# A change to a kernel

A Trainium2 kernel in raw Bass for eight cores. Each change is traced through the code before it is run; then its result is given, and at the end why.

## The inputs

From the reference program:

~~~python
kernel_name = 'mk_prb_d1_jaxref_4096_2d658f'
~~~

The reference program's inputs, by name, type and shape, before any split over the cores:

~~~text
L0_attn_x: float32 [1, 8192, 4096]
L0_attn_Wq: float32 [4096, 4096]
L0_attn_Wk: float32 [128, 4096]
L0_attn_Wv: float32 [128, 4096]
L0_attn_Wo: float32 [4096, 4096]
L0_ffn_gate_q: int32 [4096, 11008]
L0_ffn_gate_s: float32 [32, 11008]
L0_ffn_up_q: int32 [4096, 11008]
L0_ffn_up_s: float32 [32, 11008]
L0_ffn_down_q: int32 [11008, 4096]
L0_ffn_down_s: float32 [86, 4096]
~~~

## The kernel

This version passes the check below.

~~~python
import contextlib
import math
import numpy as np
import ml_dtypes
import concourse.bass as bass
import concourse.mybir as mybir
from concourse.bass_utils import run_bass_kernel_spmd
F32 = mybir.dt.float32
BF16 = mybir.dt.bfloat16
I32 = mybir.dt.int32
I16 = mybir.dt.int16
AF = mybir.ActivationFunctionType
ALU = mybir.AluOpType
NCORE = 8
S = 8192
D = 4096
NH = 32
DH = 128
NJ = 32
TOWN = 1024
THALO = 1536
NIC = 86
NHS = 8
NTC = 8
SCALE = 1.0 / math.sqrt(DH)
EPS = 1e-5
BF16NP = ml_dtypes.bfloat16
ENGS = ("sync", "gpsimd", "tensor", "vector", "scalar")
NYA = 32
NYB = 32
NYC = NIC - NYA - NYB
_kept = iter(range(NYA + NYB))
_streamed = iter(range(NYA + NYB, NIC))
ORD = [next(_streamed) if n % 4 == 3 or n == NIC - 1 else next(_kept)
       for n in range(NIC)]
FEAT = (32 * np.arange(128)[None, :] + np.arange(NJ)[:, None]).reshape(-1)
SEG = [0] * 42 + [1] * 42 + [2] * 2
def _hidden_rows():
    rows = np.zeros((NIC, 128), np.int64)
    group = np.zeros((3, 128), np.int64)
    group[:, 0:86] = np.arange(86)
    m = np.arange(42)
    group[0, 86:], group[1, 86:] = 2 * m, 2 * m + 1
    group[2, 86:] = np.where(m < 21, 84, 85)
    for n, ic in enumerate(ORD):
        rows[ic, 0:86] = 128 * np.arange(86) + n
        if n < 84:
            rows[ic, 86:] = 128 * group[SEG[n], 86:] + 86 + n % 42
        else:
            rows[ic, 86:] = 128 * group[2, 86:] + 86 + 2 * (m % 21) + n - 84
    return rows, group
QBLK = [(0, 1), (0, 2), (0, 3), (1, 4), (2, 4), (3, 4)]
SGROUPS = [
    [(0, 0, 256), (1, 0, 256), (2, 0, 512), (3, 0, 512)],
    [(4, 0, 768), (5, 0, 768)],
    [(6, 256, 768), (7, 256, 768)],
    [(8, 512, 512), (9, 512, 512), (10, 768, 256), (11, 768, 256)],
]
VW = 130
class Sem:
    def __init__(self, stack, nc, name):
        self.h = stack.enter_context(nc.semaphore(name))
        self.v = 0
class Prog:
    def __init__(self):
        self.items = {e: [] for e in ENGS}
        self.passed = {e: {} for e in ENGS}
    def op(self, eng, emit, waits=(), sem=None, n=1):
        need = []
        for s, v in waits:
            if v > self.passed[eng].get(s, 0):
                self.passed[eng][s] = v
                need.append((s.h, v))
        tok = None
        if sem is not None:
            sem.v += n
            tok = (sem, sem.v)
        self.items[eng].append((need, emit, sem, n))
        return tok
    def run(self, nc):
        def replay(obj, recs):
            for need, emit, sem, n in recs:
                for h, v in need:
                    obj.wait_ge(h, v)
                ins = emit(obj)
                if sem is not None:
                    ins.then_inc(sem.h, n)
        with nc.Block() as blk:
            for e in ENGS:
                recs = self.items[e]
                if recs:
                    (blk.sync if e == "sync" else
                     blk.gpsimd if e == "gpsimd" else
                     blk.tensor if e == "tensor" else
                     blk.vector if e == "vector" else
                     blk.scalar)(lambda obj, recs=recs: replay(obj, recs))
def build_nc():
    nc = bass.Bass("TRN2", target_bir_lowering=False)
    def din(name, shape, dt):
        return nc.dram_tensor(name, shape, dt, kind="ExternalInput").ap()
    t_xs = din("xs", [12, 128, D], F32)
    t_wk = din("wkt", [128, D], F32)
    t_wv = din("wvt", [128, D], F32)
    t_wq = din("wqt", [NH, 128, D], F32)
    t_wo = din("wot", [NHS, 128, NJ * 512], F32)
    t_gq = din("gqt", [NIC, 128, D], I32)
    t_uq = din("uqt", [NIC, 128, D], I32)
    t_dq = din("dqt", [NHS, 128, NIC * 512], I32)
    t_su = din("sut", [22, 128, 1024], F32)
    t_sdn = din("sdt", [NHS, 3, 128, 512], F32)
    t_c1 = din("c1", [128, 2 * TOWN + 32], BF16)
    t_c2 = din("c2", [128, 2 * 512 + 24], BF16)
    t_ident = din("ident", [128, 128], BF16)
    t_y = nc.dram_tensor("y", [NTC, 128, D], F32, kind="ExternalOutput").ap()
    t_xa = nc.dram_tensor("xa", [NTC, 128, D], F32, kind="Internal").ap()
    t_ysp = nc.dram_tensor("ysp", [NIC - NYA, 128, TOWN], BF16,
                           kind="Internal").ap()
    BASE = 16512
    A_WR = BASE
    A_XNT = A_WR + 32768
    A_R1 = A_XNT + 65536
    A_R2 = A_R1 + 65536
    def sb(name, shape, dt, off):
        return nc.alloc_sbuf_tensor_at(name, shape, dt, offset=off)
    wr = [sb(f"wr{i}", [128, 2048], BF16, A_WR + 4096 * i) for i in range(8)]
    xnt = sb("xnt", [128, NJ * TOWN], BF16, A_XNT)
    yb = sb("yb", [128, NYB * TOWN], BF16, A_XNT)
    NXS = 4
    xst = [sb(f"xst{i}", [128, D], F32, A_R1 + 16384 * i)
           for i in range(NXS)]
    xnb = [sb(f"xnb{i}", [128, D], BF16, A_R1 + 16384 * i)
           for i in range(NXS)]
    at = sb("at", [128, NH * TOWN], BF16, A_R1)
    ya = sb("ya", [128, NYA * TOWN], BF16, A_R1)
    o = A_R2
    c1 = sb("c1_sb", [128, 2 * TOWN + 32], BF16, o); o += 4160
    cosq, sinq = c1[:, 0:TOWN], c1[:, TOWN:2 * TOWN]
    blend = c1[:, 2 * TOWN:2 * TOWN + 32].bitcast(F32)
    ident = sb("ident_sb", [128, 128], BF16, o); o += 256
    krt = sb("krt", [128, THALO], BF16, o); o += 3072
    vaug = sb("vaug", [128, 12 * VW], BF16, o); o += 3136
    A_QR = o
    qr = [sb(f"qr{i}", [128, TOWN], BF16, o + 2048 * i) for i in range(3)]
    o += 6144
    rt1 = sb("rt1", [128, 512], F32, o); o += 2048
    rt2 = sb("rt2", [128, 512], F32, o); o += 2048
    rs = [sb(f"rs{i}", [128, 6], F32, o + 32 * i) for i in range(2)]; o += 64
    dd = [sb(f"dd{i}", [128, 4], F32, o + 32 * i) for i in range(2)]; o += 64
    rc = [sb(f"rc{i}", [128, 4], F32, o + 32 * i) for i in range(2)]; o += 64
    ww = [sb(f"ww{i}", [128, 4], F32, o + 32 * i) for i in range(2)]; o += 64
    w12 = [sb(f"w12{i}", [128, 2], F32, o + 32 * i) for i in range(2)]
    o += 64
    ct = [sb(f"ct{i}", [128, 128], F32, o + 512 * i) for i in range(2)]
    o += 1024
    ac = [sb(f"ac{i}", [128, 256], BF16, o + 512 * i) for i in range(2)]
    o += 1024
    A_PT = o
    pt = [sb(f"pt{i}", [128, 6144], BF16, o + 12288 * i) for i in range(2)]
    o += 24576
    assert o <= 229344
    p = A_PT
    xnth = [sb("xnth0", [128, NJ * 256], BF16, p),
            sb("xnth1", [128, NJ * 256], BF16, A_R1)]
    p += 16384
    vt = sb("vt", [128, 512], BF16, p); p += 1024
    c2 = sb("c2_sb", [128, 2 * 512 + 24], BF16, p); p += 2112
    cosh, sinh, vm = c2[:, 0:512], c2[:, 512:1024], c2[:, 1024:1048]
    epst = sb("epst", [128, 1], F32, p); p += 32
    bst = [sb(f"bst{i}", [128, 48], F32, p + 192 * i) for i in range(2)]
    p += 384
    mv = [sb(f"mv{i}", [128, 2], F32, p + 32 * i) for i in range(2)]; p += 64
    sd = [sb(f"sd{i}", [128, 1], F32, p + 32 * i) for i in range(2)]; p += 64
    rstd = [sb(f"rstd{i}", [128, 1], F32, p + 32 * i) for i in range(2)]
    p += 64
    nmr = [sb(f"nmr{i}", [128, 1], F32, p + 32 * i) for i in range(2)]
    p += 64
    assert p <= A_PT + 24576
    NXO = 8
    xo = [sb(f"xo{i}", [128, 512], F32,
             A_PT + 2048 * i if i < 6 else A_QR + 2048 * (i - 6))
          for i in range(NXO)]
    su = [sb(f"su{i}", [128, 1024], F32, A_R2 + 4096 * i) for i in range(2)]
    f = A_QR + 4096
    sdn = [sb(f"sdn{i}", [128, 512], F32, f + 2048 * i) for i in range(3)]
    f += 2048 * 3
    assert A_R2 + 8192 + 2048 <= A_QR and f + 2048 <= A_PT
    NYT = 3
    f2 = A_PT + 12288
    sg = [sb(f"sg{i}", [128, TOWN], F32, f2 + 4096 * i) for i in range(2)]
    f2 += 8192
    yt = [sb(f"yt{i}", [128, TOWN], BF16,
             f2 + 2048 * i if i < 2 else f) for i in range(NYT)]
    assert f2 + 4096 <= A_PT + 24576
    NYR = 7
    yc = [sb(f"yc{i}", [128, TOWN], BF16,
             A_R2 + 8192 if i == 0 else
             A_R2 + 2048 * (i - 1) if i < 5 else
             A_PT + 12288 + 2048 * (i - 5)) for i in range(NYR)]
    st = contextlib.ExitStack()
    with st:
        ps = st.enter_context(nc.psum_tensor("ps", [128, 4096], F32))
        def bank(i):
            return ps[:, i * 512:(i + 1) * 512]
        def bankbf(i):
            return bank(i).bitcast(BF16)
        def sem(name):
            return Sem(st, nc, name)
        s_pe, s_dve, s_act = sem("s_pe"), sem("s_dve"), sem("s_act")
        s_x = [sem(f"s_x{i}") for i in range(NXS)]
        s_c1 = sem("s_c1")
        s_c2 = sem("s_c2")
        s_id = sem("s_id")
        s_xp = [sem(f"s_xp{i}") for i in range(3)]
        s_w = [sem(f"s_w{i}") for i in range(8)]
        s_su = [sem(f"s_su{i}") for i in range(2)]
        s_sd = [sem(f"s_sd{i}") for i in range(3)]
        s_xo = [sem(f"s_xo{i}") for i in range(NXO)]
        s_yt = [sem(f"s_yt{i}") for i in range(NYT)]
        s_yb = [sem(f"s_yb{i}") for i in range(4)]
        s_yc = [sem(f"s_yc{i}") for i in range(NYR)]
        P = Prog()
        def pe(emit, waits=(), inc=True):
            return P.op("tensor", emit, waits, s_pe if inc else None)
        def dve(emit, waits=()):
            return P.op("vector", emit, waits, s_dve)
        def act(emit, waits=()):
            return P.op("scalar", emit, waits, s_act)
        def dma(eng, out, in_, waits, sm):
            return P.op(eng, lambda e: e.dma_start(out, in_), waits, sm, 16)
        bank_free = [[] for _ in range(8)]
        halves = []
        for src in (t_wk, t_wv):
            halves += [(src[:, c:c + 2048], 2048) for c in (0, 2048)]
        for h in range(NH):
            halves += [(t_wq[h][:, c:c + 2048], 2048)
                       for c in (0, 2048)]
        H_Q = 4
        H_O = len(halves)
        for hs in range(NHS):
            halves += [(t_wo[hs][:, c:c + 2048], 2048)
                       for c in range(0, NJ * 512, 2048)]
        H_G = len(halves)
        for ic in range(NIC):
            for src in (t_gq, t_uq):
                halves += [(src[ic][:, c:c + 2048], 2048)
                           for c in (0, 2048)]
        H_D = len(halves)
        for hs in range(NHS):
            for i0 in range(0, NIC, 4):
                n = 512 * min(4, NIC - i0)
                halves.append((t_dq[hs][:, i0 * 512:i0 * 512 + n], n))
        NHALF = len(halves)
        NPH = (NIC + 3) // 4
        w_landed = {}
        w_ready = {}
        su_landed = {}
        sd_landed = {}
        def w_load(i, waits=()):
            src, n = halves[i]
            sl = i % 8
            dst = wr[sl][:, 0:n]
            if i >= H_G:
                dst = dst.bitcast(I16)
            w_landed[i] = dma("gpsimd", dst, src, waits, s_w[sl])
            if i < H_G:
                w_ready[i] = w_landed[i]
        def w_release(i, tok):
            if i + 8 < NHALF:
                w_load(i + 8, [tok])
        NG = 22
        def su_load(g, waits):
            if g < NG:
                su_landed[g] = dma("sync", su[g % 2][:, :], t_su[g], waits,
                                   s_su[g % 2])
        def sd_load(hs, seg, waits):
            if hs < NHS:
                sd_landed[(hs, seg)] = dma("sync", sdn[seg][:, :],
                                           t_sdn[hs, seg], waits, s_sd[seg])
        def dq_op(w, scale, waits):
            n, c = w.shape[-1], scale.shape[-1]
            w3 = w.rearrange("p (a c) -> p a c", c=c)
            s3 = scale.unsqueeze(1).broadcast_to([128, n // c, c])
            return dve(lambda v: v.scalar_tensor_tensor(
                w3, w.bitcast(I16).rearrange("p (a c) -> p a c", c=c), -8.0,
                s3, ALU.add, ALU.mult), waits)
        def dequant(i):
            if i < H_G or i >= NHALF or i in w_ready:
                return
            n = halves[i][1]
            w = wr[i % 8]
            if i < H_D:
                ic, which = (i - H_G) // 4, (i - H_G) // 2 % 2
                g, c = ic // 4, which * 512 + ic % 4 * 128
                w_ready[i] = dq_op(w[:, 0:n], su[g % 2][:, c:c + 128],
                                   [w_landed[i], su_landed[g]])
                if (i - H_G) % 16 == 15:
                    su_load(g + 2, [w_ready[i]])
                return
            hs, q = (i - H_D) // NPH, (i - H_D) % NPH
            for seg in range(3):
                ps_ = [p for p in range(4 * q, 4 * q + n // 512)
                       if SEG[p] == seg]
                if not ps_:
                    continue
                a, b = ps_[0] - 4 * q, ps_[-1] + 1 - 4 * q
                w_ready[i] = dq_op(w[:, a * 512:b * 512], sdn[seg][:, :],
                                   [w_landed[i], sd_landed[(hs, seg)]])
                if ps_[-1] == NIC - 1 or SEG[ps_[-1] + 1] != seg:
                    sd_load(hs + 1, seg, [w_ready[i]])
        XORD = [2, 3, 4, 5, 6, 7, 8, 9, 0, 1, 10, 11]
        x_landed = {}
        x_norm = {}
        def x_load(n):
            if n == 0:
                x_piece[:] = [dma("sync", xst[0][:, c * 1024:(c + 1) * 1024],
                                  t_xs[XORD[0]][:, c * 1024:(c + 1) * 1024],
                                  [], s_x[0] if c == 3 else s_xp[c])
                              for c in range(4)]
                x_landed[0] = x_piece[3]
                return
            waits = [x_tr[n - NXS]] if n >= NXS else []
            x_landed[n] = dma("sync", xst[n % NXS][:, :], t_xs[XORD[n]],
                              waits, s_x[n % NXS])
        x_piece = []
        id_landed = dma("scalar", ident[:, :], t_ident, [], s_id)
        for n in range(NXS):
            x_load(n)
        epst_set = dve(lambda v: v.memset(epst[:, :], EPS))
        xt_i = 0
        xt_evac = {}
        def tr_bank():
            nonlocal xt_i
            xt_i += 1
            return 4 + xt_i % 4
        def x_stats(n, between=()):
            x, p2 = xst[n % NXS], n % 2
            between = dict(between)
            for c in range(8):
                t = dve(lambda v, c=c: v.bn_stats(
                    bst[p2][:, c * 6:(c + 1) * 6],
                    x[:, c * 512:(c + 1) * 512]),
                    [x_piece[c // 2] if n == 0 else x_landed[n]])
                if c in between:
                    between[c]()
            x_stat[n] = dve(lambda v: v.bn_aggr(mv[p2][:, :], bst[p2][:, :]),
                            [t])
        x_stat = {}
        x_half = {}
        x_scale = {}
        def x_root(n):
            p2 = n % 2
            x_sd[n] = act(lambda s: s.activation(
                sd[p2][:, :], mv[p2][:, 1:2], AF.Sqrt, bias=epst[:, :],
                scale=1.0), [x_stat[n], epst_set])
        x_sd = {}
        def x_rstd(n):
            p2 = n % 2
            t = dve(lambda v: v.reciprocal(rstd[p2][:, :], sd[p2][:, :]),
                    [x_sd[n]])
            x_scale[n] = dve(lambda v: v.scalar_tensor_tensor(
                nmr[p2][:, :], mv[p2][:, 0:1], -1.0, rstd[p2][:, :],
                ALU.mult, ALU.mult), [t])
        def x_normal(n):
            x, p2 = xst[n % NXS], n % 2
            w = D // 2 if n in (0, 11) else D
            for c in range(0, D, w):
                x_norm[n] = act(lambda s, c=c: s.activation(
                    xnb[n % NXS][:, c:c + w], x[:, c:c + w], AF.Identity,
                    bias=nmr[p2][:, :], scale=rstd[p2][:, :]),
                    [x_scale[n]] + ([x_norm[n]] if c else []))
                x_half[(n, c // 2048)] = x_norm[n]
        def x_turn(n):
            for jb in range(4):
                b = tr_bank()
                def tr(t, jb=jb, b=b):
                    for k in range(8):
                        j = jb * 8 + k
                        ins = t.transpose(
                            bankbf(b)[:, k * 128:(k + 1) * 128],
                            xnb[n % NXS][:, j * 128:(j + 1) * 128],
                            ident[:, :])
                    return ins
                t_tr = pe(tr, [x_half.get((n, jb // 2), x_norm[n]),
                               id_landed] + bank_free[b])
                turned[(n, jb)] = b, t_tr
            x_tr[n] = t_tr
            if n + NXS < 12:
                x_load(n + NXS)
        turned = {}
        def x_copy(n, eng, *jbs):
            ti = XORD[n]
            if 2 <= ti < 10:
                dst, w, off = xnt, TOWN, (ti - 2) * 128
            else:
                dst, w, off = xnth[ti // 10], 256, (ti % 2) * 128
            d3 = dst[:, :].rearrange("p (j t) -> p j t", t=w)
            for jb in jbs:
                b, t_tr = turned[(n, jb)]
                oap = d3[:, jb * 8:(jb + 1) * 8, off:off + 128]
                iap = bankbf(b).rearrange("p (j t) -> p j t", t=128)
                if eng is act:
                    ev = act(lambda s, oap=oap, iap=iap: s.activation(
                        oap, iap, AF.Copy, bias=0.0, scale=1.0), [t_tr])
                else:
                    ev = dve(lambda v, oap=oap, iap=iap: v.tensor_copy(
                        oap, iap), [t_tr])
                bank_free[b] = [ev]
                xt_evac.setdefault(n, []).append(ev)
        x_tr = {}
        rt_free = []
        def rope_steps(dst, src, cos, sin, waits, done):
            n = src.shape[-1]
            dve(lambda v: v.tensor_tensor(rt1[:, 0:n], src, cos, ALU.mult),
                waits + rt_free)
            dve(lambda v: v.tensor_tensor(rt2[64:128, 0:n], src[0:64, :],
                                          sin[0:64, :], ALU.mult))
            yield
            t_src = dve(lambda v: v.tensor_tensor(
                rt2[0:64, 0:n], src[64:128, :], sin[64:128, :], ALU.mult))
            t = dve(lambda v: v.tensor_tensor(dst, rt1[:, 0:n], rt2[:, 0:n],
                                              ALU.add), [t_src])
            rt_free[:] = [t]
            done(t_src, t)
        k_ready = {}
        v_ready = []
        def kv_half(rhs, n, which, half, waits=(), b=None, c0=0):
            b = 2 + which if b is None else b
            i = 2 * which + half
            def mm(t):
                for j in range(half * 16, half * 16 + 16):
                    ins = t.matmul(
                        bank(b)[:, c0:c0 + n],
                        wr[i][:, (j % 16) * 128:(j % 16 + 1) * 128],
                        rhs(j), start=(j == 0), stop=(j == NJ - 1))
                return ins
            return pe(mm, list(waits) + [w_ready[i]]
                      + (bank_free[b] if half == 0 else []), inc=half == 1)
        def k_finish(t_k, n, kcol, cos, sin, c_landed, b=2):
            def done(t_src, t):
                bank_free[b] = [t_src]
                for kc in range(kcol // 128, (kcol + n) // 128):
                    k_ready[kc] = t
            return rope_steps(krt[:, kcol:kcol + n], bank(b)[:, 0:n], cos,
                              sin, [t_k, c_landed], done)
        def v_copy(t_v, n, b=3):
            nonlocal vt_full
            vt_full = act(lambda s: s.activation(
                vt[:, 0:n], bank(b)[:, 0:n], AF.Copy, bias=0.0, scale=1.0),
                [t_v] + v_tr)
            bank_free[b] = [vt_full]
        vt_full = None
        v_tr = []
        def v_finish(n, kcol):
            b = tr_bank()
            def vtr(te):
                for k in range(n // 128):
                    ins = te.transpose(bankbf(b)[:, k * 128:(k + 1) * 128],
                                       vt[:, k * 128:(k + 1) * 128],
                                       ident[:, :])
                return ins
            t_tr = pe(vtr, [vt_full] + bank_free[b])
            v_tr[:] = [t_tr]
            k0 = kcol // 128
            ev = act(lambda s: s.activation(
                vaug[:, :].rearrange("p (k n) -> p k n", n=VW)[
                    :, k0:k0 + n // 128, 0:128],
                bankbf(b)[:, 0:n].rearrange("p (k n) -> p k n", n=128),
                AF.Copy, bias=0.0, scale=1.0), [t_tr])
            bank_free[b] = [ev]
            v_ready.append(ev)
        q_tok = {}
        rope_tok = {}
        def q_part(h, g):
            ts, half = g // 2, g % 2
            i = H_Q + 2 * h + half
            def mm(t):
                for k in range(16):
                    j = half * 16 + k
                    ins = t.matmul(
                        bank(ts)[:, :], wr[i % 8][:, k * 128:(k + 1) * 128],
                        xnt[:, j * TOWN + ts * 512:j * TOWN + ts * 512 + 512],
                        start=(j == 0), stop=(j == NJ - 1))
                return ins
            t = pe(mm, [w_ready[i]] + xnt_ready[ts]
                   + (bank_free[ts] if half == 0 else []))
            if ts == 1:
                w_release(i, t)
            if half == 1:
                q_tok[(h, ts)] = t
        def q_rope(h, ts, part):
            c = ts * 512 + part * 256
            waits = [q_tok[(h, ts)], c1_landed]
            if (h - 3, 3) in sc_tok:
                waits.append(sc_tok[(h - 3, 3)])
            def done(t_src, t):
                bank_free[ts] = [t_src]
                rope_tok[(h, 2 * ts + part)] = t
            yield from rope_steps(
                qr[h % 3][:, c:c + 256],
                bank(ts)[:, part * 256:part * 256 + 256],
                cosq[:, c:c + 256], sinq[:, c:c + 256], waits, done)
        sc_tok = {}
        xnt_ready = {0: [], 1: []}
        def evacuated(n):
            return xt_evac[n]
        def own(ts):
            return lambda j: xnt[:, j * TOWN + ts * 512:
                                 j * TOWN + ts * 512 + 512]
        def halo(side):
            return lambda j: xnth[side][:, j * 256:j * 256 + 256]
        def rest(*steps):
            for st_ in steps:
                for _ in st_:
                    pass
        def kv_pair(which, pair, waits=()):
            c = pair * 256
            rhs = lambda j: xnt[:, j * TOWN + c:j * TOWN + c + 256]
            kv_half(rhs, 256, which, 0, waits, c0=c)
            return kv_half(rhs, 256, which, 1, c0=c)
        def step(n, at2=None, at4=None, at6=None):
            def scale():
                x_rstd(n - 1)
                x_normal(n - 1)
            def bank0():
                x_copy(n - 2, dve, 0)
            between = {1: scale, 2: at2, 3: bank0 if n in (6, 7, 8) else None,
                       4: at4, 6: at6}
            x_stats(n, {c: f for c, f in between.items() if f is not None})
            x_root(n)
            x_turn(n - 1)
            x_copy(n - 1, act, *((1, 2, 3) if n < 8 else (0, 1, 2, 3)))
        def both(r):
            return lambda: next(r, None), lambda: next(r, None)
        w_load(0, [x_landed[2]])
        w_load(1, [x_landed[2]])
        w_load(2, [x_landed[3]])
        w_load(3, [x_landed[3]])
        x_stats(0)
        x_root(0)
        x_rstd(0)
        x_normal(0)
        c1_landed = dma("scalar", c1[:, :], t_c1, [], s_c1)
        c2_landed = dma("scalar", c2[:, :], t_c2, [], s_c2)
        for n in (1, 2, 3):
            x_stats(n)
            x_root(n)
            x_turn(n - 1)
            x_copy(n - 1, dve, 0)
            x_rstd(n)
            x_normal(n)
            x_copy(n - 1, act, 1, 2, 3)
        kv_pair(0, 0, evacuated(1))
        x_turn(3)
        x_stats(4, {3: lambda: x_copy(3, dve, 0)})
        x_copy(3, act, 1, 2, 3)
        x_root(4)
        kv_pair(1, 0)
        xnt_ready[0] = evacuated(3)
        t_k = kv_pair(0, 1, xnt_ready[0])
        step(5)
        w_load(4, [x_landed[5]])
        w_load(5, [x_landed[5]])
        t_v = kv_pair(1, 1)
        step(6)
        rope = k_finish(t_k, 512, 256, cosq[:, 0:512], sinq[:, 0:512],
                        c1_landed)
        step(7, None, *both(rope))
        rest(rope)
        q_part(0, 0)
        v_copy(t_v, 512)
        step(8)
        w_load(6, [x_landed[10]])
        w_load(7, [x_landed[10]])
        v_finish(512, 256)
        q_part(0, 1)
        rope = q_rope(0, 0, 0)
        step(9, None, *both(rope))
        rest(rope)
        xnt_ready[1] = evacuated(7)
        kv_half(own(1), 512, 0, 0, xnt_ready[1])
        t_k = kv_half(own(1), 512, 0, 1)
        rope = q_rope(0, 0, 1)
        step(10, None, *both(rope))
        rest(rope)
        kv_half(own(1), 512, 1, 0)
        t_v = kv_half(own(1), 512, 1, 1)
        rope = k_finish(t_k, 512, 768, cosq[:, 512:1024],
                        sinq[:, 512:1024], c1_landed)
        step(11, None, *both(rope))
        x_rstd(11)
        x_normal(11)
        rest(rope)
        v_copy(t_v, 512)
        kv_half(halo(0), 256, 0, 0, evacuated(9))
        t_k = kv_half(halo(0), 256, 0, 1)
        v_finish(512, 768)
        x_turn(11)
        x_copy(11, act, 1, 3)
        x_copy(11, dve, 0, 2)
        kv_half(halo(0), 256, 1, 0)
        t_v = kv_half(halo(0), 256, 1, 1)
        v_copy(t_v, 256)
        pt_free = {0: [t_v], 1: []}
        rest(k_finish(t_k, 256, 0, cosh[:, 0:256], sinh[:, 0:256],
                      c2_landed))
        q_part(0, 2)
        v_finish(256, 0)
        q_part(0, 3)
        rest(q_rope(0, 1, 0), q_rope(0, 1, 1))
        v_ready.append(dve(lambda v: v.tensor_copy(
            vaug[:, :].rearrange("p (k n) -> p k n", n=VW)[:, :, 128:130],
            vm.rearrange("p (k n) -> p k n", n=2)), [c2_landed]))
        PTOFF = []
        c0 = 0
        for grp in SGROUPS:
            for kc, q0, n in grp:
                PTOFF.append((c0, q0))
                c0 += n
        sg_tok = {}
        av_tok = {}
        comb = {}
        at_ready = {}
        def scores(h, g):
            def mm(t):
                col = 0
                for kc, q0, n in SGROUPS[g]:
                    d0 = 0
                    while d0 < n:
                        m = min(n - d0, 512 - (col + d0) % 512)
                        ins = t.matmul(
                            ps[:, 1024 + col + d0:1024 + col + d0 + m],
                            krt[:, kc * 128:(kc + 1) * 128],
                            qr[h % 3][:, q0 + d0:q0 + d0 + m],
                            start=True, stop=True)
                        d0 += m
                    col += n
                return ins
            last_q = max(q0 + n for _, q0, n in SGROUPS[g])
            t = pe(mm, [rope_tok[(h, p)] for p in range(last_q // 256)]
                   + [k_ready[kc] for kc, _, _ in SGROUPS[g]]
                   + bank_free[2] + bank_free[3] + bank_free[4])
            sc_tok[(h, g)] = t
            if g == 0 and h >= 2:
                pt_free[h % 2] = [av_tok[(h - 2, 3)]]
            t = act(lambda s: s.activation(
                pt[h % 2][:, g * 1536:(g + 1) * 1536], ps[:, 1024:2560],
                AF.Sigmoid, bias=0.0, scale=SCALE), [t] + pt_free[h % 2])
            sg_tok[(h, g)] = t
            for b in (2, 3, 4):
                bank_free[b] = [t]
        def av(h, b, between):
            def mm(t):
                for qi in range(2):
                    qc = 2 * b + qi
                    for part in range(3):
                        for k2 in range(2):
                            kc = 2 * (b + part) + k2
                            off, q0 = PTOFF[kc]
                            ins = t.matmul(
                                ps[:, (5 + qi) * 512 + part * VW:
                                   (5 + qi) * 512 + part * VW + VW],
                                pt[h % 2][:, off + qc * 128 - q0:
                                          off + qc * 128 - q0 + 128],
                                vaug[:, kc * VW:(kc + 1) * VW],
                                start=(k2 == 0), stop=(k2 == 1))
                return ins
            t = pe(mm, [sg_tok[(h, 3)]] + v_ready + bank_free[5]
                   + bank_free[6])
            av_tok[(h, b)] = t
            p2 = b % 2
            r = ps[:, 2560 + 128:]
            sums = bass.AP(r.tensor, r.offset,
                           [r.ap[0], [512, 2], [VW, 2], [VW, 2]])
            v3 = lambda x: x[:, :].rearrange("p (c t) -> p c t", t=2)
            t = dve(lambda v: v.tensor_reduce(
                v3(dd[p2]), sums, mybir.AxisListType.X, ALU.add), [t])
            t = dve(lambda v: v.reciprocal(rc[p2][:, :], dd[p2][:, :]), [t])
            t_w = dve(lambda v: v.tensor_tensor(
                ww[p2][:, :], rc[p2][:, :], blend[:, 4 * b:4 * b + 4],
                ALU.mult), [t])
            dve(lambda v: v.tensor_reduce(
                w12[p2][:, :], v3(ww[p2]), mybir.AxisListType.X, ALU.add),
                [t_w])
            ap = lambda qi, part: ps[:, (5 + qi) * 512 + part * VW:
                                     (5 + qi) * 512 + part * VW + 128]
            for qi in range(2):
                t_c = act(lambda s, qi=qi: s.activation(
                    ct[qi][:, :], ap(qi, 0), AF.Identity, bias=0.0,
                    scale=ww[p2][:, 2 * qi:2 * qi + 1]), [t_w])
            next(between, None)
            t1 = (s_dve, s_dve.v)
            for qi in range(2):
                dve(lambda v, qi=qi: v.scalar_tensor_tensor(
                    ct[qi][:, :], ap(qi, 1), w12[p2][:, qi:qi + 1],
                    ct[qi][:, :], ALU.mult, ALU.add), [t1, t_c])
            t2 = (s_dve, s_dve.v)
            tr = [tr_tok[(h, b - 2)]] if b >= 2 else (
                [tr_tok[(h - 1, b + 2)]] if h else [])
            for qi in range(2):
                t = dve(lambda v, qi=qi: v.scalar_tensor_tensor(
                    ac[p2][:, qi * 128:(qi + 1) * 128], ap(qi, 2),
                    ww[p2][:, 2 * qi + 1:2 * qi + 2], ct[qi][:, :],
                    ALU.mult, ALU.add), [t2] + tr)
            bank_free[5] = [t]
            bank_free[6] = [t]
            comb[(h, b)] = t
            for _ in between:
                pass
        tr_tok = {}
        def av_tr(h, b):
            def mm(t):
                for qi in range(2):
                    qc = 2 * b + qi
                    ins = t.transpose(bankbf(7)[:, qc * 128:(qc + 1) * 128],
                                      ac[b % 2][:, qi * 128:(qi + 1) * 128],
                                      ident[:, :])
                return ins
            tr_tok[(h, b)] = pe(mm, [comb[(h, b)]]
                                + (bank_free[7] if b == 0 else []))
            if b == 3:
                t = act(lambda s: s.activation(
                    at[:, h * TOWN:(h + 1) * TOWN], bankbf(7), AF.Copy,
                    bias=0.0, scale=1.0), [tr_tok[(h, b)]])
                bank_free[7] = [t]
                at_ready[h] = t
        NFK = 28
        def o_fill(tc, k0, k1):
            def mm(t):
                for k in range(k0, k1):
                    i = H_O + k // 4
                    ins = t.matmul(
                        bank(tc), at[:, k * TOWN + tc * 128:
                                     k * TOWN + tc * 128 + 128],
                        wr[i % 8][:, k % 4 * 512:k % 4 * 512 + 512],
                        start=(k == 0), stop=False)
                return ins
            pe(mm, [w_ready[H_O + k // 4] for k in range(k0, k1)]
               + [at_ready[k1 - 1]] + (bank_free[tc] if k0 == 0 else []),
               inc=False)
        def ropes(h, g):
            if g == 4:
                h, g = h + 1, 0
            if g < 2 and 0 < h < NH:
                return q_rope(h, 1, g)
            if g >= 2 and h + 1 < NH:
                return q_rope(h + 1, 0, g - 2)
            return iter(())
        fills = {}
        for tc in range(2):
            for n in range(2):
                fills[(NH - 1, 2 * tc + n)] = [
                    (tc, n * NFK // 2, (n + 1) * NFK // 2)]
        for g in range(4):
            fills[(NH, g)] = [(2 + g, 0, NFK * 3 // 4)] if g < 3 else [
                (2 + n, NFK * 3 // 4, NFK) for n in range(3)]
        xo_tok = {}
        xo_landed = {}
        def xo_load(src, hs, extra=(), eng="scalar"):
            for tc in range(NTC):
                xo_landed[tc] = dma(
                    eng, xo[tc][:, :],
                    src[tc][:, hs * 512:(hs + 1) * 512],
                    xo_tok[tc] + list(extra), s_xo[tc])
        scores(0, 0)
        q_part(1, 0)
        scores(0, 1)
        kv_half(halo(1), 256, 0, 0, evacuated(11), 5)
        t_k = kv_half(halo(1), 256, 0, 1, b=5)
        rest(k_finish(t_k, 256, 1280, cosh[:, 256:512], sinh[:, 256:512],
                      c2_landed, 5))
        scores(0, 2)
        kv_half(halo(1), 256, 1, 0, b=6)
        t_v = kv_half(halo(1), 256, 1, 1, b=6)
        v_copy(t_v, 256, 6)
        for i in range(4):
            w_release(i, t_k if i < 2 else t_v)
        q_part(1, 1)
        v_finish(256, 1280)
        scores(0, 3)
        rest(ropes(0, 2))
        q_part(1, 2)
        rest(ropes(0, 3))
        q_part(1, 3)
        rest(ropes(0, 4))
        pt_free[1] = [t_k, t_v, v_ready[-1], k_ready[11], v_ready[0]]
        for h in range(1, NH + 1):
            if h == NH:
                xo_tok.update({tc: [av_tok[(NH - 2, 3)], sc_tok[(NH - 1, 3)]]
                               for tc in range(NTC)})
                xo_load(t_xs[2:10], 0, eng="sync")
            for g in range(4):
                if h < NH:
                    scores(h, g)
                if h + 1 < NH:
                    q_part(h + 1, g)
                for fill in fills.get((h, g), []):
                    o_fill(*fill)
                av(h - 1, g, ropes(h, g + 1))
                if g >= 1:
                    av_tr(h - 1, g - 1)
                elif h >= 2:
                    av_tr(h - 2, 3)
        attn_done = [av_tok[(NH - 1, 3)], comb[(NH - 1, 3)],
                     sg_tok[(NH - 1, 3)]]
        def xo_evac(dst, hs):
            for tc in range(NTC):
                t = dve(lambda v, tc=tc: v.tensor_tensor(
                    xo[tc][:, :], bank(tc), xo[tc][:, :], ALU.add),
                    [xo_landed[tc], pass_tok[(hs, tc)]])
                bank_free[tc] = [t]
                xo_tok[tc] = [dma("scalar",
                                  dst[tc][:, hs * 512:(hs + 1) * 512],
                                  xo[tc][:, :], [t], s_xo[tc])]
        pass_tok = {}
        for tc in range(5):
            o_fill(tc, NFK, NH - 1)
        av_tr(NH - 1, 3)
        def pass_half(hs, i, ks, nk, lhs, lwaits, tcs=range(NTC)):
            for tc in tcs:
                first, last = ks[0] == 0, ks[-1] == nk - 1
                def mm(t, tc=tc):
                    for k in ks:
                        ins = t.matmul(
                            bank(tc), lhs(k, tc),
                            wr[i % 8][:, k % 4 * 512:k % 4 * 512 + 512],
                            start=(k == 0), stop=(k == nk - 1))
                    return ins
                t = pe(mm, [w_ready[i]] + lwaits
                       + (bank_free[tc] if first else []),
                       inc=last or tc == NTC - 1)
                if last:
                    pass_tok[(hs, tc)] = t
            if tcs[-1] == NTC - 1:
                w_release(i, t)
            return t
        r2_free = attn_done + [at_ready[NH - 1]]
        def at_lhs(k, tc):
            return at[:, k * TOWN + tc * 128:k * TOWN + tc * 128 + 128]
        for hs in range(NHS):
            for q in range(8):
                i = H_O + hs * 8 + q
                for d2 in range(4, 6):
                    dequant(i + d2)
                ks = list(range(4 * q, 4 * q + 4))
                lw = [at_ready[ks[-1]]] if hs == 0 else []
                if hs == 0 and q == 7:
                    pass_half(hs, i, [NH - 1], NJ, at_lhs, lw, range(5))
                t_o = pass_half(hs, i, ks, NJ, at_lhs, lw,
                                range(5, NTC) if hs == 0 else range(NTC))
            xo_evac(t_xa, hs)
            if hs + 1 < NHS:
                xo_load(t_xs[2:10], hs + 1)
            if hs == 0:
                for g in range(2):
                    su_load(g, r2_free + [t_o])
                for seg in range(3):
                    sd_load(0, seg, r2_free + [t_o])
        o_read = t_o
        xa_stored = [x for tk in xo_tok.values() for x in tk]
        y_tok = {}
        ysp_stored = {}
        yt_free = {i: [] for i in range(NYT)}
        pend = None
        yc_landed = {}
        yc_n = 0
        def yc_load():
            nonlocal yc_n
            n = yc_n
            if n >= NHS * NYC:
                return
            yc_n += 1
            sl, ic = n % NYR, NYA + NYB + n % NYC
            yc_landed[n] = dma("sync", yc[sl][:, :], t_ysp[ic - NYA],
                               yc_free[sl] + [ysp_stored[ic]], s_yc[sl])
        for ic in range(NIC):
            par = ic % 2
            for which in range(2):
                i0 = H_G + ic * 4 + which * 2
                dequant(i0 + 4)
                dequant(i0 + 5)
                if which == 0 and pend is not None:
                    pic, sl, toks = pend
                    ysp_stored[pic] = dma("sync", t_ysp[pic - NYA],
                                          yt[sl][:, :], toks, s_yt[sl])
                    yt_free[sl] = [ysp_stored[pic]]
                    pend = None
                if which == 0 and ic == NIC - 1:
                    su_read = w_ready[H_D - 1]
                    yc_free = {n: r2_free if n == 0 else
                               [su_read] if n < 5 else
                               [y_tok[(NIC - 2, 1)]] for n in range(NYR)}
                    while yc_n < NYR:
                        yc_load()
                outs = []
                for ts in range(2):
                    b = 4 * par + 2 * which + ts
                    for half in range(2):
                        i = i0 + half
                        def mm(t, i=i, b=b, half=half, ts=ts):
                            for k in range(16):
                                j = half * 16 + k
                                ins = t.matmul(
                                    bank(b),
                                    wr[i % 8][:, k * 128:(k + 1) * 128],
                                    xnt[:, j * TOWN + ts * 512:
                                        j * TOWN + ts * 512 + 512],
                                    start=(j == 0), stop=(j == NJ - 1))
                            return ins
                        t = pe(mm, [w_ready[i]]
                               + (bank_free[b] if half == 0 else []),
                               inc=(ts == 1 or half == 1))
                        if ts == 1:
                            w_release(i, t)
                    outs.append(t)
                if which == 0:
                    si = []
                    for ts in range(2):
                        waits = [outs[ts]]
                        if ic >= 2:
                            waits.append(y_tok[(ic - 2, ts)])
                        elif ic == 0:
                            waits += attn_done + [at_ready[NH - 1]]
                        t = act(lambda s, ts=ts, par=par: s.activation(
                            sg[par][:, ts * 512:(ts + 1) * 512],
                            bank(4 * par + ts), AF.Silu, bias=0.0,
                            scale=1.0), waits)
                        bank_free[4 * par + ts] = [t]
                        si.append(t)
                else:
                    if ic < NYA:
                        dst, c, free = ya, ic * TOWN, [o_read]
                    else:
                        sl = ic % NYT
                        dst, c, free = yt[sl], 0, yt_free[sl]
                    for ts in range(2):
                        b = 4 * par + 2 + ts
                        t = dve(lambda v, ts=ts, par=par, b=b, dst=dst, c=c:
                                v.tensor_tensor(
                                    dst[:, c + ts * 512:c + ts * 512 + 512],
                                    sg[par][:, ts * 512:(ts + 1) * 512],
                                    bank(b), ALU.mult),
                                [si[ts], outs[ts]] + free)
                        bank_free[b] = [t]
                        y_tok[(ic, ts)] = t
                    if ic >= NYA:
                        pend = (ic, sl, [y_tok[(ic, 0)], y_tok[(ic, 1)]])
        gu_read = t
        gu_pe = (s_pe, s_pe.v)
        pic, sl, toks = pend
        ysp_stored[pic] = dma("sync", t_ysp[pic - NYA], yt[sl][:, :], toks,
                              s_yt[sl])
        xo_load(t_xa, 0, xa_stored)
        yb_landed = []
        for q in range(4):
            ic = NYA + 8 * q
            waits = [gu_pe] + [ysp_stored[x] for x in range(ic, ic + 8)]
            yb_landed.append(dma(
                "scalar", yb[:, q * 8 * TOWN:(q + 1) * 8 * TOWN].rearrange(
                    "p (a t) -> p a t", t=TOWN),
                t_ysp[8 * q:8 * q + 8].rearrange("a p t -> p a t"),
                waits, s_yb[q]))
        for hs in range(NHS):
            def lhs(k, tc, hs=hs):
                ic = ORD[k]
                if ic < NYA:
                    src, c = ya, ic * TOWN
                elif ic < NYA + NYB:
                    src, c = yb, (ic - NYA) * TOWN
                else:
                    n = hs * NYC + ic - NYA - NYB
                    src, c = yc[n % NYR], 0
                return src[:, c + tc * 128:c + tc * 128 + 128]
            n_half = NPH if hs + 1 < NHS else NPH - 3
            for q in range(n_half):
                i = H_D + hs * NPH + q
                dequant(i + 4)
                ks = list(range(4 * q, min(4 * q + 4, NIC)))
                lw = []
                used = []
                for k in ks:
                    ic = ORD[k]
                    if ic >= NYA + NYB:
                        used.append(hs * NYC + ic - NYA - NYB)
                        lw.append(yc_landed[used[-1]])
                    elif ic >= NYA and hs == 0:
                        lw.append(yb_landed[(ic - NYA) // 8])
                if hs == 0 and q == 0:
                    lw.append(y_tok[(NYA - 1, 1)])
                t = pass_half(hs, i, ks, NIC, lhs, lw)
                for n in used:
                    yc_free[n % NYR] = [t]
                    yc_load()
            for tc in range(NTC) if n_half < NPH else ():
                def mm(t, tc=tc):
                    for k in range(4 * n_half, NIC):
                        i = H_D + hs * NPH + k // 4
                        ins = t.matmul(
                            bank(tc), lhs(k, tc),
                            wr[i % 8][:, k % 4 * 512:k % 4 * 512 + 512],
                            start=False, stop=(k == NIC - 1))
                    return ins
                pass_tok[(hs, tc)] = pe(
                    mm, [w_ready[H_D + hs * NPH + q]
                         for q in range(n_half, NPH)]
                    + [yc_landed[hs * NYC + ORD[k] - NYA - NYB]
                       for k in range(4 * n_half, NIC)
                       if ORD[k] >= NYA + NYB])
            xo_evac(t_y, hs)
            if hs + 1 < NHS:
                xo_load(t_xa, hs + 1)
        P.op("sync", lambda sy: sy.nop(), [x for tk in xo_tok.values() for x in tk])
        P.run(nc)
    return nc
def _rope_tables():
    inv = (1.0 / (10000.0 ** (np.arange(0, DH, 2, dtype=np.float32) / DH))
           ).astype(np.float32)
    tpos = np.arange(S, dtype=np.float32)
    f = np.outer(tpos, inv)
    cosf = np.zeros((S, DH), np.float32)
    sinf = np.zeros((S, DH), np.float32)
    cosf[:, 0::2] = np.cos(f)
    cosf[:, 1::2] = np.cos(f)
    sinf[:, 0::2] = np.sin(f)
    sinf[:, 1::2] = np.sin(f)
    return cosf, sinf
def _blend_for_core(c):
    bl = np.zeros((128, 16), np.float32)
    for b in range(4):
        for qi in range(2):
            alpha = (qi * 128 + np.arange(128, dtype=np.float32)) / 255.0
            if c == 0 and b == 0:
                alpha = np.ones(128, np.float32)
            bl[:, b * 4 + qi * 2] = 1.0 - alpha
            bl[:, b * 4 + qi * 2 + 1] = alpha
    return bl
def kernel(L0_attn_x, L0_attn_Wq, L0_attn_Wk, L0_attn_Wv, L0_attn_Wo,
           L0_ffn_gate_q, L0_ffn_gate_s, L0_ffn_up_q, L0_ffn_up_s,
           L0_ffn_down_q, L0_ffn_down_s):
    x = np.ascontiguousarray(np.asarray(L0_attn_x).reshape(S, D),
                             dtype=np.float32)
    Wq = np.asarray(L0_attn_Wq, np.float32)
    Wk = np.asarray(L0_attn_Wk, np.float32)
    Wv = np.asarray(L0_attn_Wv, np.float32)
    Wo = np.asarray(L0_attn_Wo, np.float32)
    gate_q = np.asarray(L0_ffn_gate_q, np.int32)
    up_q = np.asarray(L0_ffn_up_q, np.int32)
    down_q = np.asarray(L0_ffn_down_q, np.int32)
    gate_s = np.asarray(L0_ffn_gate_s, np.float32)
    up_s = np.asarray(L0_ffn_up_s, np.float32)
    down_s = np.asarray(L0_ffn_down_s, np.float32)
    x, Wq, Wk, Wv = x[:, FEAT], Wq[:, FEAT], Wk[:, FEAT], Wv[:, FEAT]
    Wo = Wo[FEAT]
    rows, group = _hidden_rows()
    hid = rows.reshape(-1)
    gate_q, up_q = gate_q[FEAT][:, hid], up_q[FEAT][:, hid]
    down_q = down_q[hid][:, FEAT]
    sut = np.zeros((22, 128, 2, 4, 128), np.float32)
    for which, s in enumerate((gate_s, up_s)):
        s = np.repeat(s[:, hid], 4, axis=0).reshape(128, NIC, 128)
        for ic in range(NIC):
            sut[ic // 4, :, which, ic % 4] = s[:, ic]
    sut = sut.reshape(22, 128, 1024)
    sdt = np.ascontiguousarray(
        down_s[:, FEAT][group].reshape(3, 128, NHS, 512).transpose(2, 0, 1, 3))
    wqt = np.ascontiguousarray(
        Wq.reshape(NH, DH, NJ, 128).transpose(0, 3, 2, 1).reshape(NH, 128, D))
    wkt = np.ascontiguousarray(
        Wk.reshape(DH, NJ, 128).transpose(2, 1, 0).reshape(128, D))
    wvt = np.ascontiguousarray(
        Wv.reshape(DH, NJ, 128).transpose(2, 1, 0).reshape(128, D))
    wot = np.ascontiguousarray(
        Wo.reshape(NHS, 512, NJ, 128).transpose(0, 3, 2, 1)
        .reshape(NHS, 128, NJ * 512))
    gqt = np.ascontiguousarray(
        gate_q.reshape(NJ, 128, NIC, 128).transpose(2, 1, 0, 3)
        .reshape(NIC, 128, D))
    uqt = np.ascontiguousarray(
        up_q.reshape(NJ, 128, NIC, 128).transpose(2, 1, 0, 3)
        .reshape(NIC, 128, D))
    dqt = np.ascontiguousarray(
        down_q.reshape(NIC, 128, NHS, 512)[ORD].transpose(2, 1, 0, 3)
        .reshape(NHS, 128, NIC * 512))
    ident = np.eye(128).astype(BF16NP)
    cosf, sinf = _rope_tables()
    in_maps = []
    for c in range(NCORE):
        lo = 1024 * c - 256
        xs = np.zeros((THALO, D), np.float32)
        a, b = max(0, lo), min(S, lo + THALO)
        xs[a - lo:b - lo] = x[a:b]
        cpad = np.zeros((THALO, DH), np.float32)
        spad = np.zeros((THALO, DH), np.float32)
        vpad = np.zeros(THALO, np.float32)
        cpad[a - lo:b - lo] = cosf[a:b]
        spad[a - lo:b - lo] = sinf[a:b]
        vpad[a - lo:b - lo] = 1.0
        rows = np.r_[256:1280, 0:256, 1280:1536]
        cosb = np.ascontiguousarray(cpad[rows].T).astype(BF16NP)
        sinT = spad[rows].T
        sinb = np.concatenate([sinT[64:], -sinT[:64]], 0).astype(BF16NP)
        vmask = np.repeat(vpad.reshape(12, 128).T[:, :, None], 2, 2)
        in_maps.append(dict(
            xs=xs.reshape(12, 128, D), wqt=wqt, wkt=wkt, wvt=wvt, wot=wot,
            gqt=gqt, uqt=uqt, dqt=dqt, sut=sut, sdt=sdt,
            c1=np.concatenate(
                [cosb[:, :TOWN], sinb[:, :TOWN],
                 _blend_for_core(c).view(BF16NP)], 1),
            c2=np.concatenate(
                [cosb[:, TOWN:], sinb[:, TOWN:],
                 vmask.reshape(128, 24).astype(BF16NP)], 1),
            ident=ident))
    nc = build_nc()
    res = run_bass_kernel_spmd(nc, in_maps, core_ids=list(range(NCORE)))
    y = np.empty((S, D), np.float32)
    y[:, FEAT] = np.concatenate(
        [np.asarray(r["y"], np.float32).reshape(TOWN, D)
         for r in res.results], axis=0)
    return y.reshape(1, S, D)
~~~

## The check

Each version is built for the chip and then run in the instruction-level simulator with its race detector on. The run must end, and the outputs must be finite and agree with the reference within bounds. A version can fail by a data race, a semaphore race, a deadlock, NaN or inf, wrong values, a read of memory that it has not written, or a refusal by the build. The simulator fills memory that was never written with NaN and refuses most reads of bytes that still belong to an earlier tile.

## Change 1, to the kernel above

~~~diff
--- before.py
+++ after.py
@@ -512,23 +512,18 @@
             for st_ in steps:
                 for _ in st_:
                     pass
-        def kv_pair(which, pair, waits=()):
-            c = pair * 256
-            rhs = lambda j: xnt[:, j * TOWN + c:j * TOWN + c + 256]
-            kv_half(rhs, 256, which, 0, waits, c0=c)
-            return kv_half(rhs, 256, which, 1, c0=c)
         def step(n, at2=None, at4=None, at6=None):
             def scale():
                 x_rstd(n - 1)
                 x_normal(n - 1)
             def bank0():
                 x_copy(n - 2, dve, 0)
-            between = {1: scale, 2: at2, 3: bank0 if n in (6, 7, 8) else None,
+            between = {1: scale, 2: at2, 3: bank0 if n > 5 else None,
                        4: at4, 6: at6}
             x_stats(n, {c: f for c, f in between.items() if f is not None})
             x_root(n)
             x_turn(n - 1)
-            x_copy(n - 1, act, *((1, 2, 3) if n < 8 else (0, 1, 2, 3)))
+            x_copy(n - 1, act, 1, 2, 3)
         def both(r):
             return lambda: next(r, None), lambda: next(r, None)
         w_load(0, [x_landed[2]])
@@ -549,19 +544,19 @@
             x_rstd(n)
             x_normal(n)
             x_copy(n - 1, act, 1, 2, 3)
-        kv_pair(0, 0, evacuated(1))
         x_turn(3)
         x_stats(4, {3: lambda: x_copy(3, dve, 0)})
         x_copy(3, act, 1, 2, 3)
         x_root(4)
-        kv_pair(1, 0)
-        xnt_ready[0] = evacuated(3)
-        t_k = kv_pair(0, 1, xnt_ready[0])
         step(5)
         w_load(4, [x_landed[5]])
         w_load(5, [x_landed[5]])
-        t_v = kv_pair(1, 1)
+        xnt_ready[0] = evacuated(3)
+        kv_half(own(0), 512, 0, 0, xnt_ready[0])
+        t_k = kv_half(own(0), 512, 0, 1)
         step(6)
+        kv_half(own(0), 512, 1, 0)
+        t_v = kv_half(own(0), 512, 1, 1)
         rope = k_finish(t_k, 512, 256, cosq[:, 0:512], sinq[:, 0:512],
                         c1_landed)
         step(7, None, *both(rope))
@@ -569,10 +564,10 @@
         q_part(0, 0)
         v_copy(t_v, 512)
         step(8)
-        w_load(6, [x_landed[10]])
-        w_load(7, [x_landed[10]])
         v_finish(512, 256)
         q_part(0, 1)
+        w_load(6, [x_landed[7]])
+        w_load(7, [x_landed[7]])
         rope = q_rope(0, 0, 0)
         step(9, None, *both(rope))
         rest(rope)
@@ -590,6 +585,7 @@
         x_rstd(11)
         x_normal(11)
         rest(rope)
+        x_copy(10, dve, 0)
         v_copy(t_v, 512)
         kv_half(halo(0), 256, 0, 0, evacuated(9))
         t_k = kv_half(halo(0), 256, 0, 1)
~~~

### Trace

1. The hunks in order:
   - `kv_pair` is removed. It used banks 2 and 3 and `wr[0..3]`.
   - In `step`, the `bank0` hook now runs for n > 5, so steps 9, 10 and 11 gain it. ScalarE copies only jb 1, 2, 3 in every step, so steps 8 to 11 lose jb 0 there.
   - The four `kv_pair` calls go. `kv_half(own(0), 512, 0, ...)` runs after step 5 into bank 2, and `kv_half(own(0), 512, 1, ...)` runs after step 6 into bank 3. `xnt_ready[0]` moves to after step 5.
   - `w_load(6)` and `w_load(7)` move below `q_part(0, 1)` and wait on `x_landed[7]`.
   - `x_copy(10, dve, 0)` is added after `rest(rope)` of step 11.

2. K and V for own tokens 0 to 511. `kv_half(own(0), 512, 0, 0, xnt_ready[0])` reads `xnt` columns 0 to 511 of each j block. XORD[0..3] is 2..5, so those columns come from turns 0 to 3. `xt_evac[3]` is complete before step 5: `x_stats(4, {3: ... x_copy(3, dve, 0)})` adds the VectorE token and `x_copy(3, act, 1, 2, 3)` the ScalarE tokens. The engine counters are cumulative over one in-order queue each, so these waits cover turns 0 to 2 too. The V product has no such wait of its own but follows K on the PE queue, where the waits already passed. Output is 512 fp32, one bank exactly. Start is on j == 0 and stop on j == 31. Closed.

3. Does the K product's result survive to its reader? `k_finish(t_k, 512, 256, ...)` runs in step 7 on bank 2 and waits `t_k`. The next writer of bank 2 is the K product of `own(1)` after step 9, with `bank_free[2] = [t_src]` set when the rope generator was drained by `rest(rope)`. For V, `v_copy(t_v, 512)` sets `bank_free[3]` before the V product of `own(1)`. The removed calls carried `evacuated(1)`, which only their own reads needed.

4. Weight loads. `w_load(6, [x_landed[7]])` writes `wr[6]`. Its first reader is `q_part(1, 0)`, i = 4 + 2 = 6, which waits `w_ready[6]`. `x_landed[7]` was created in `x_turn(3)`, when n + 4 = 7 was loaded, so the name exists. Nothing used `wr[6]` or `wr[7]` earlier. `q_part(0, 0)` and `q_part(0, 1)` use i = 4 and 5, whose loads are enqueued after step 5. No problem here.

5. Transposes share banks 4 to 7 through `tr_bank`, which does `xt_i += 1` and returns `4 + xt_i % 4`. Turn 0 takes xt_i = 1, 2, 3, 4, so banks 5, 6, 7, 4 for jb 0, 1, 2, 3. Each turn advances by four, so turns 0 to 7 all put jb 0 in bank 5. Turn 7 happens in step 8 and leaves xt_i = 32.

6. Steps 6, 7 and 8 are unchanged as to the hook. Step 6 copies (4, 0), step 7 copies (5, 0) and step 8 copies (6, 0) from bank 5, each before that step's `x_turn(n - 1)` reuses bank 5. `bank_free[5]` is then the VectorE token for (6, 0) when turn 7 is traced. Turn 7 waits on it correctly.

7. After turn 7, step 8 now runs `x_copy(7, act, 1, 2, 3)`. Banks 6, 7 and 4 get new `bank_free` tokens. Bank 5 holds the transposed (7, 0) block, and `bank_free[5]` is still the token of (6, 0). The copy of (7, 0) is emitted only by the hook of step 9, after chunk 3 of its statistics.

8. What comes between step 8 and step 9? `v_finish(512, 256)`. Its `b = tr_bank()` makes xt_i = 33, and 4 + 33 % 4 = 5. So it picks bank 5. Its transposes write `bankbf(5)[:, 0:512]` (four blocks of 128 bf16) under the waits `[vt_full] + bank_free[5]`.

9. Do those waits cover the pending read? `vt_full` is the ScalarE `v_copy` issued before step 8. `bank_free[5]` is the VectorE copy of (6, 0), which precedes turn 7. Neither lies after the VectorE copy of (7, 0). No earlier PE wait helps either, because that copy is emitted later than everything PE has waited for: its token does not exist when `v_finish` is recorded.

10. Is the order fixed the other way? The copy of (7, 0) in step 9 waits only `t_tr` of turn 7, from `turned[(7, 0)]`. Preceding VectorE work in step 9 is the statistics of n = 9, `x_rstd(8)` and chunks 2 and 3. They wait on `x_landed[9]` and `x_sd[8]`, and neither depends on the `v_finish` transposes. Thus a VectorE read of bank 5 and a PE write of bank 5 have no ordering. Also, the ScalarE evacuation of `v_finish` reads bank 5 unordered with the VectorE read; the Trainium skill's PSUM page states that two engines on one bank and quadrant at once is a `PSUM_COLLISION`, reads against reads included.

11. The consequence for data: if the transposes go first, which is likely since VectorE has statistics to do, the first half of the (7, 0) block in `xnt` becomes V data. The unprotected pair is present on every schedule, whatever the values become. The old rule `(0, 1, 2, 3)` for n ≥ 8 had ScalarE empty bank 5 before `v_finish`.

12. The remaining hooks. After `v_finish`, turn 8 takes xt_i 34..37, banks 6, 7, 4, 5. Its jb 3 in bank 5 waits for the token left by the step 9 copy. Jb 0 of turns 8, 9 and 10 is in bank 6. Steps 10 and 11 copy (8, 0) and (9, 0) before the next turn, and the new `x_copy(10, dve, 0)` precedes `v_finish(512, 768)`, where xt_i = 46 gives bank 6. That one is covered.

13. `evacuated(7)` is read after step 9 and `evacuated(9)` after step 11, so both lists hold the VectorE token by then. The late copy of (10, 0) goes to `xnth[1]` at `A_R1`. Turn 10 follows turn 8 on PE, the last reader of `xnb[0]`. No wait points forward, so no deadlock appears.

14. Weighing: the only fault is bank 5 between `x_turn(7)` and the step 9 copy. Wrong V or K input values could follow, but the unordered accesses to one bank are certain and should be what the race detector reports first. The forecast is a data race.

Verdict before the run: it fails with a data race (chance of passing: 3 in 100).

### Result

The version failed with a data race.

~~~text
PsumBankConflict: PSUM bank conflict (core 0): PE WRITE(ps) and the earlier DVE READ(ps) both use PSUM bank 5, partitions 0-31, and nothing orders them: the earlier instruction is DVE instruction #116 and engine PE is only synchronized with DVE instructions through #104.
Prior Instruction I-27346 : DVE TensorCopy out=[dt.bfloat16@xnt_51_set+896:[[32768, 128], [1024, 8], [1, 128]]] in=[dt.bfloat16@ps_set+5120:[[8192, 128], [1, 1024]]]  update:S[s_dve]++1
Current Instruction I-2462 :  PE Matmult out=[dt.bfloat16@ps_set+5120:[[8192, 128], [1, 128]]] in=[dt.bfloat16@ident_sb_64_set:[[128, 128], [1, 128]], dt.bfloat16@vt_90_set:[[512, 128], [1, 128]]] start_tensor_calc=True stop_tensor_calc=True is_transpose=True tile_size=(128, 128) tile_position=(0, 0) 
~~~

## Trying a fix

Steps 7 to 10 found this. PE WRITE(ps) is the transpose of `vt` from `v_finish(512, 256)`. DVE instruction #116 is the copy of (7, 0) in step 9; #104 is that of (6, 0), twelve earlier. The copy of (7, 0) must be recorded before `v_finish`.

~~~diff
--- before.py
+++ after.py
@@ -519,5 +519,6 @@
             def bank0():
                 x_copy(n - 2, dve, 0)
-            between = {1: scale, 2: at2, 3: bank0 if n > 5 else None,
+            between = {1: scale, 2: at2,
+                       3: bank0 if n > 5 and n != 9 else None,
                        4: at4, 6: at6}
             x_stats(n, {c: f for c, f in between.items() if f is not None})
@@ -565,4 +566,5 @@
         v_copy(t_v, 512)
         step(8)
+        x_copy(7, dve, 0)
         v_finish(512, 256)
         q_part(0, 1)
~~~

With (7, 0) copied before `v_finish(512, 256)`, `bank_free[5]` holds that copy's token, so the transposes wait for it. Step 9 must skip its hook, or (7, 0) would be copied again after bank 5 is rewritten. The copy waits only for turn 7, whose inputs were recorded in step 8, so no cycle arises. Blocks (8, 0), (9, 0) and (10, 0) stay in bank 6 until copied. The remaining risk is a second fault in the moved products or loads, which looks small. Chance of passing: 92 in 100.

The patched version passed the check.

The pass confirms that recording the copy of (7, 0) before `v_finish(512, 256)` closes the race; the patched version was not run on a chip. The patch cures the fault. It gives up deferring that copy past the first statistics of step 9, but VectorE still does it. Recording it on ScalarE, as before the change, would also mend it. No run tested the other hunks alone.

## Why change 1 failed

A PE write and a VectorE access of one PSUM bank in the same 32-partition quadrant must be ordered; the message reports that nothing orders them, and the rule is on the Trainium skill's PSUM page. By that page a chip is harmed too, with a collision error if they overlap. By the code, `xnt` can receive V data if the transposes land first. Before the change, ScalarE emptied the bank in step 8, and `v_finish` waited on that copy's token.

The trace in hindsight. The forecast was right. Steps 7 to 9 decided it, and step 10 showed that the reverse order is not enforced either. One detail of step 3 is false: the rope of `k_finish` has one `yield`, so the second `next` from `both(rope)`, inside step 7, already runs `done` and sets `bank_free[2]`, and `rest(rope)` finds nothing left. The ordering that step 3 concludes still holds. Its last sentence is too wide: of the removed calls only `kv_pair(0, 0, evacuated(1))` carried `evacuated(1)`, and `kv_pair(0, 1, xnt_ready[0])` carried `evacuated(3)`. The message does not show which access would land first, nor any V data in `xnt`. Step 10 also names the ScalarE evacuation of `v_finish` against the VectorE read in bank 5. The message does not report that pair. In the patched version it is ordered as well, since the evacuation waits for the transposes and they wait for the VectorE copy.

To carry over. When the evacuation of a rotating PSUM bank is deferred to a later step, list every bank allocation recorded in between, and check that the bank's free token is already that of the deferred read and not of the previous one, or that another wait orders the new write after that read.
